# A change to a kernel

A Trainium2 kernel in raw Bass for eight cores. Each change is traced through the code before it is run; then its result is given, and at the end why.

## The inputs

The reference program's inputs, by name, type and shape, before any split over the cores:

~~~text
L0_attn_x: float32 [8, 4096, 1024]
L0_attn_W_in: float32 [1024, 1024]
L0_attn_W_alpha: float32 [1024, 1024]
L0_attn_b_alpha: float32 [1024]
L0_attn_W_beta: float32 [1024, 1024]
L0_attn_b_beta: float32 [1024]
L0_attn_W_v: float32 [1024, 1024]
L0_attn_b_v: float32 [1024]
L0_attn_W_out: float32 [1024, 1024]
L0_ffn_gamma1: float32 [1024]
L0_ffn_Wq: float32 [1024, 1024]
L0_ffn_bq: float32 [1024]
L0_ffn_Wdown: float32 [1024, 64]
L0_ffn_bdown: float32 [64]
L0_ffn_Wup: float32 [64, 2048]
L0_ffn_bup: float32 [2048]
L0_ffn_Wo: float32 [1024, 1024]
L0_ffn_bo: float32 [1024]
L0_ffn_gamma2: float32 [1024]
L0_ffn_Wg: float32 [1024, 8]
L0_ffn_bg: float32 [8]
L0_ffn_We: float32 [8, 1024, 1024]
~~~

## The kernel

This version passes the check below. Parts that the changes do not touch are left out, as marked.

~~~python
import contextlib
import numpy as np
import concourse.bass as bass
import concourse.mybir as mybir
from concourse.alu_op_type import AluOpType as OP
from concourse.bass_utils import run_bass_kernel_spmd
F32 = mybir.dt.float32
BF16 = mybir.dt.bfloat16
AF = mybir.ActivationFunctionType
AX = mybir.AxisListType.X
D = 1024
NCH = 8
# ... lines 13 to 106 left out
def build_program():
# ... lines 108 to 159 left out
    bst = sb("bst", [128, 48], F32)
    bst1 = sb("bst1", [128, 48], F32)
    st1 = sb("st1", [128, 8], F32)
    st2 = sb("st2", [128, 8], F32)
    sml = sb("sml", [128, 128], F32)
    lgt = sb("lgt", [128, 32], F32)
    gex = sb("gex", [128, 32], F32)
    gat = sb("gat", [128, 48], BF16)
    gatf = sb("gatf", [128, 32], F32)
    xT = X[:, 0:4096]
    Xf = X[:, :].bitcast(F32)
    tm1 = Y[:, 4096:8192]
    stgh = [X[:, 0:4096].bitcast(F32), X[:, 4096:8192].bitcast(F32)] + [t[:, :].bitcast(F32) for t in (we[1], we[2])]
    w0s = [Y[:, 0:4096], wm[1], qt[:, 0:4096], qt[:, 4096:8192], kt[:, 0:4096], kt[:, 4096:8192], wm[2], wm[0],
           we[0], h2T, Y[:, 0:4096], wm[1], wm[2], wm[0]]
    fsl = [[Y[:, i * 2048:(i + 1) * 2048] for i in range(4)],
           [X[:, 4096:6144], X[:, 6144:8192], GB[:, 0:2048], GB[:, 2048:4096]]]
    xst = [R3[:, (2 + i) * 1024:(3 + i) * 1024] for i in range(2)]
    gtr = qt[96:108, 0:512]
    vt = R3[:, 0:2048].bitcast(BF16)
    ub = R3
    ta = [R3[:, i * 512:(i + 1) * 512] for i in range(2)]
    tb_ = [R3[:, (2 + i) * 512:(3 + i) * 512] for i in range(2)]
    tv = [R3[:, (4 + i) * 512:(5 + i) * 512] for i in range(2)]
    hb = [R3[:, (6 + i) * 512:(7 + i) * 512] for i in range(2)]
    C_BA, C_BB, C_BV, C_G1, C_G2, C_E1, C_E12, C_E2 = 0, 8, 16, 24, 32, 40, 41, 42
    L1, R1, N1 = 0, 4, 8
    L2, R2, N2 = (12, 96), (20, 104), (28, 112)
    SS, L3, RU, NB3 = 36, 40, 44, 48
    GM, GS, GR = 52, 56, 60
    MX, RS, SUMS = 64, 76, 84
    G_E1, G_S2, G_O = 0, 1024, 2048
    bk = [ctx.enter_context(nc.psum_tensor(f"bank{i}", [128, 512], F32)) for i in range(8)]
    bkb = [b[:, :].bitcast(BF16) for b in bk]
    s_c1, s_c2, s_bo = sem("s_const1"), sem("s_const2"), sem("s_bo")
    s_sw = sem("s_smallw")
    s_xb = [sem(f"s_xb{i}") for i in range(NB)]
    s_ld = [sem(f"s_ld{i}") for i in range(4)]
    s_ce = [sem(f"s_ce{i}") for i in range(NEU)]
    s_fl = [sem(f"s_fl{i}") for i in range(2)]
    s_tf = [sem(f"s_tf{i}") for i in range(4)]
    c_cm = sem("c_cm")
    s_x = [sem(f"s_x{i}") for i in range(2)]
    s_xl = [sem(f"s_xl{i}") for i in range(2)]
    s_xq = [sem(f"s_xq{i}") for i in range(NB)]
    s_o = [sem(f"s_o{i}") for i in range(2)]
    s_cv = [sem(f"s_cv{i}") for i in range(NMU)]
    s_wm = [sem(f"s_wm{i}") for i in range(NM)]
    s_we = [sem(f"s_we{i}") for i in range(NE)]
    p_t1, p_win, p_abv, p_wout = sem("p_t1"), sem("p_win"), sem("p_abv"), sem("p_wout")
    p_t2, p_wdn, p_wup, p_wq = sem("p_t2"), sem("p_wdn"), sem("p_wup"), sem("p_wq")
    p_s, p_ptv, p_o, p_wo = sem("p_s"), sem("p_ptv"), sem("p_o"), sem("p_wo")
    p_t3, p_gate, p_ec = sem("p_t3"), sem("p_gate"), sem("p_ec")
    a_xp, a_abv, a_sh, a_ln2, a_h = sem("a_xp"), sem("a_abv"), sem("a_sh"), sem("a_ln2"), sem("a_h")
    a_z, a_q, a_vv, a_p, a_o = sem("a_z"), sem("a_q"), sem("a_vv"), sem("a_p"), sem("a_o")
    a_r3, a_h2, a_ge, a_l1, a_l1a = sem("a_r3"), sem("a_h2"), sem("a_ge"), sem("a_l1"), sem("a_l1a")
    v_set, v_t1, v_sc, v_g, v_x1 = sem("v_set"), sem("v_t1"), sem("v_sc"), sem("v_g"), sem("v_x1")
    v_st2, v_nm2, v_t2, v_k, v_vd = sem("v_st2"), sem("v_nm2"), sem("v_t2"), sem("v_k"), sem("v_vd")
    v_mx, v_rs, v_ptv, v_o, v_u = sem("v_mx"), sem("v_rs"), sem("v_ptv"), sem("v_o"), sem("v_u")
    v_nb3, v_t3, v_gm, v_gt = sem("v_nb3"), sem("v_t3"), sem("v_gm"), sem("v_gt")
    v_st1, v_nm1, v_ev, v_xu = sem("v_st1"), sem("v_nm1"), sem("v_ev"), sem("v_xu")
    v_pr, v_gtc, v_ec = sem("v_pr"), sem("v_gtc"), sem("v_ec")
    p_gt, s_gw, s_gb, a_u = sem("p_gt"), sem("s_gw"), sem("s_gb"), sem("a_u")
    g_set, g_pn, v_fm = sem("g_set"), sem("g_pn"), sem("v_fm")
    s_t1, s_t2, s_wd, g_wd = sem("s_t1"), sem("s_t2"), sem("s_wd"), sem("g_wd")
    def opair(j, hl, r):
        return bk[4 + j % 2][64 * r:64 * r + 64, :].rearrange(
            "p (k r l u i) -> p k r l u i", k=2, r=2, l=2, i=8)[:, :, r, hl]
    def orow(t, j, hl, r):
        oT = tm if t == 0 else F1
        return oT[64 * hl:64 * hl + 64, :].rearrange(
            "p (u j k r i) -> p k u j r i", u=8, j=16, k=2, i=8)[:, :, :, j, r]
    def gate_bank(t):
        return bk[6 if 0 < t < NT - 1 else 2]
    def n_banks(tau):
        return 2 if tau < W0 else 4
    def plain_bank(tau, k):
        return bk[(6, 7, 0, 1)[k % n_banks(tau)]]
    def gt_bank(t):
        return bkb[7 if t < NT - 1 else 3]
# ... lines 240 to 246 stand in the diff
        sync.dma_start(out=idb[:, :], in_=idb_d).then_inc(s_c1, 16)
        for b in range(NB):
            sync.dma_start(out=xs[0][:, b * D:(b + 1) * D],
                           in_=xin[b * 128:(b + 1) * 128, :]).then_inc(s_xb[b], 16)
        def wb(u):
            sync.wait_ge(c_cm, 2 * u + 2)
            sync.dma_start(out=wscr[u * 128:(u + 1) * 128, :], in_=w0s[u][:, 0:4096]).then_inc(s_cv[u], 16)
        def load_m(idx):
            if idx < 2 * NMU or idx >= NT * NMU:
                return
            u = idx % NMU
            if idx < 2 * NMU + NM:
                sync.wait_ge(s_cv[11 + idx - 2 * NMU], 16)
            if idx < 3 * NMU:
                sync.wait_ge(s_cv[u], 16)
            sync.dma_start(out=wm[idx % NM][:, :],
                           in_=wscr[u * 128:(u + 1) * 128, :]).then_inc(s_wm[idx % NM], 16)
        def load_e(idx):
            if idx >= ubase(NT):
                return
            tau, u, form = split_unit(idx)
            if idx == 0:
                sync.wait_ge(p_wout, 16)
                sync.wait_ge(s_cv[8], 16)
            elif idx < NE:
                sync.wait_ge(c_cm, 2 * NMU)
            if idx < NEU:
                sync.wait_ge(s_ce[idx], 16)
            if form is not None and tau == W0:
                sync.wait_ge(s_tf[form], 48)
            u += NMU
            sync.dma_start(out=we[idx % NE][:, :],
                           in_=wscr[u * 128:(u + 1) * 128, :]).then_inc(s_we[idx % NE], 16)
        def load_x(t):
            sl = t % 2
            if t >= 2:
                sync.wait_ge(s_o[sl], 64 * (t // 2))
            sync.dma_start(out=xs[sl][:, :].rearrange("p (b f) -> p b f", f=D),
                           in_=xin[t * TT:(t + 1) * TT, :].rearrange("(b p) f -> p b f", p=128)
                           ).then_inc(s_x[sl], 16)
        def load_xl(t, b):
            if b >= 2:
                sync.wait_ge(a_l1a, t * 4 + b - 1)
            sync.dma_start(out=xst[b % 2], in_=xin[t * TT + b * 128:t * TT + (b + 1) * 128, :]
                           ).then_inc(s_xl[b % 2], 16)
        done = [0]
        def store(tau, b):
            sync.dma_start(out=xout[tau * TT + b * 128:tau * TT + (b + 1) * 128, :],
                           in_=xs[tau % 2][:, b * D:(b + 1) * D]).then_inc(s_o[tau % 2], 16)
        def ec(t, n):
            tau = t - 1
            for _ in range(n):
                p = done[0]
                done[0] += 1
                k = p - pbase(tau)
                if k % 4 == 3 if k < n_plain(tau) else k % 2 == 1:
                    sync.wait_ge(p_ec, p + 1)
                    load_e(unit_of(tau, k) + NE)
                if tau < W0:
                    if k >= NPL - 4:
                        sync.wait_ge(v_ec, p + 1)
                        store(tau, k % 4)
                    continue
                if p == pos(tau, 5, 4):
                    sync.wait_ge(v_ev, ev_count(tau, 4, 1))
                    store(tau, 2)
                    store(tau, 3)
                if k == npieces(tau) - 1:
                    for tb in range(2):
                        sync.wait_ge(v_ev, ev_count(tau, 6, tb))
                        store(tau, tb)
        sync.wait_ge(s_xb[2], 16)
        load_x(1)
        sync.wait_ge(c_cm, 20)
        for u in range(12):
            wb(u)
        for u in range(2, 6):
            sync.wait_ge(s_cv[u], 16)
        sync.wait_ge(p_abv, 24 + 16)
        sync.dma_start(out=qt[64:72, :], in_=qm_d).then_inc(s_c2, 16)
# ... lines 327 to 538 left out
    def pe_prog(pe):
# ... lines 540 to 557 left out
        def ec_block(tau, k):
# ... lines 559 to 570 left out
            elif new and i > 1:
# ... lines 572 to 603 left out
        def t1(t, parts):
            for p in parts:
# ... lines 606 to 609 left out
                bb = bkb[6 + p % 2 if t == 1 else p]
# ... lines 611 to 616 left out
        def win(t):
            xin_t = (F1, tm, X)[min(t, 2)]
            for mc in range(NCH):
# ... lines 620 to 638 left out
                if t >= 2 and mc == 5:
                    t3(t - 1)
        def abv(t):
            for ci in range(24):
# ... lines 643 to 659 left out
                                   start=(kc == 0), stop=(kc == NCH - 1))
                mm.then_inc(p_abv, 1)
                if t >= 2 and ci == 1:
                    gate(t - 1)
                if t - 1 >= W0:
                    if ci == 6:
                        gate_t(t - 1)
                if t == 0:
                    if ci == 8:
                        t1(1, (0, 1))
                    if ci == 14:
                        t1(1, (2, 3))
                if t == 1:
                    if ci == 14:
                        t2(0, (0, 1))
                    if ci == 20:
                        t2(0, (2, 3))
                    if ci == 23:
                        wdn(0)
        def wout(t, u):
            w = wait_m(t, 8 + u % 2)
            tb = u // 2
            if u == 0:
                pe.wait_ge(v_g, t * 8 + 8)
            if t == 1:
                b = bk[6 + u % 2]
                if u >= 2:
                    pe.wait_ge(v_x1, t * 8 + u - 1)
            else:
                b = bk[u % 4]
                if u >= 4:
                    pe.wait_ge(v_x1, t * 8 + u - 3)
            for kc in range(NCH):
                mm = pe.matmul(b[:, :], F1[:, kc * 512 + tb * 128:kc * 512 + (tb + 1) * 128],
                               w[:, kc * 512:(kc + 1) * 512],
                               start=(kc == 0), stop=(kc == NCH - 1))
            mm.then_inc(p_wout, 1)
        def t2(t, parts):
            h = F1 if t == 1 else tm
            for p in parts:
                if p == 0:
                    pe.wait_ge(a_h, t * 4 + 4)
                    if t == 1:
                        pe.wait_ge(v_o, 16)
                        pe.wait_ge(a_o, 16)
                if t == 0:
                    bb = bkb[6 + p % 2]
                    if p >= 2:
                        pe.wait_ge(v_t2, 2 * p - 2)
                else:
                    bb = bkb[(4, 5, 0, 1)[p]]
                for q in range(2):
                    for b in range(NB):
                        kc = 2 * p + q
                        mm = pe.transpose(bb[:, q * 512 + b * 128:q * 512 + (b + 1) * 128],
                                          h[:, b * D + kc * 128:b * D + (kc + 1) * 128], idb[:, :])
                mm.then_inc(p_t2, 1)
        def wdn(t):
            hT = tm1 if t == 0 else F2
            if t == 0:
                pe.wait_ge(s_sw, 32)
                pe.wait_ge(g_wd, 1)
            if t >= 2:
                pe.wait_ge(s_t2, 64 * (t - 1))
            for kc in range(NCH):
                if t == 1 or t == 0 and kc >= 5:
                    pe.wait_ge(v_t2, t * 8 + kc + 1)
                elif t == 0 and kc == 0:
                    pe.wait_ge(v_t2, 6)
                mm = pe.matmul(bk[6 if t < 2 else 2][:, :], wdnb[:, kc * 128:(kc + 1) * 128],
                               hT[:, kc * 512:(kc + 1) * 512],
                               start=(kc == 0), stop=(kc == NCH - 1))
            mm.then_inc(p_wdn, 1)
        def wq(t):
            hT = tm1 if t == 0 else F2
            if t == 0:
                pe.wait_ge(a_abv, 48 - 3)
            for mc in range(NCH + 1):
                if mc < NCH:
                    if mc % 4 == 0:
                        w = wait_m(t, 10 + mc // 4)
                    if mc >= 2:
                        pe.wait_ge(a_q, t * 8 + mc - 1)
                    for kc in range(NCH):
                        mm = pe.matmul(bk[mc % 2][:, :],
                                       w[:, (mc % 4) * 1024 + kc * 128:(mc % 4) * 1024 + (kc + 1) * 128],
# ... lines 746 to 752 stand in the diff
                        pe.wait_ge(a_z, t + 1)
                        if t == 0:
                            pe.wait_ge(a_abv, 48)
                    if hd == 3 and t == 1:
                        pe.wait_ge(v_gm, 1)
                    if hd >= 4:
                        pe.wait_ge(v_k, t * 16 + hd - 3)
                        if hd % 2 == 0:
                            pe.wait_ge(a_vv, t * 8 + (hd - 4) // 2 + 1)
                        else:
                            pe.wait_ge(v_vd, t * 8 + (hd - 4) // 2 + 1)
                    r0 = 64 * (hd % 2)
                    pe.matmul(bk[(3, 4, 5, 2)[hd % 4]][:, :], wupb[r0:r0 + 64, (hd // 2) * 128:(hd // 2 + 1) * 128],
                              zb[r0:r0 + 64, :], start=True, stop=True).then_inc(p_wup, 1)
                if t >= 1 and mc in (2, 5):
                    ec(t, 1)
        def score(t, j):
            if j == 0:
                pe.wait_ge(a_q, t * 8 + 8)
                pe.wait_ge(v_k, t * 16 + 16)
                if t == 0:
                    pe.wait_ge(s_c2, 48)
            if j >= 2:
                pe.wait_ge(a_p, t * 16 + j - 1)
            for g in range(4):
                gg = j * 4 + g
                mm = pe.matmul(bk[j % 2][:, g * 128:(g + 1) * 128],
                               qt[0:72, gg * 128:(gg + 1) * 128],
                               kt[0:72, gg * 128:(gg + 1) * 128], start=True, stop=True)
            mm.then_inc(p_s, 1)
        def pv(t, j):
            pe.wait_ge(v_ptv, t * 16 + j + 1)
            if j >= 2:
                pe.wait_ge(v_o, t * 16 + j - 1)
                pe.wait_ge(a_o, t * 16 + j - 1)
            bo = bk[4 + j % 2]
            for g in range(4):
                mm = pe.matmul(bo[:, g * 128:(g + 1) * 128],
                               ptv[j % 2][:, 512 + (g // 2) * 128:512 + (g // 2 + 1) * 128],
                               ptv[j % 2][:, g * 128:(g + 1) * 128], start=True, stop=True)
            mm.then_inc(p_o, 1)
        def att(t):
            if t >= 1:
                ec(t, n_s0(t)[0])
            score(t, 0)
            if t >= 1:
                ec(t, n_s0(t)[1])
            score(t, 1)
            if t >= 1:
                ec(t, n_s0(t)[2])
            for j in range(16):
                if j + 2 < 16:
                    score(t, j + 2)
                if t >= 1:
                    ec(t, n_att(t)[j][0])
                if j >= 1:
                    pv(t, j - 1)
                if j == 0:
                    pe.wait_ge(a_vv, t * 8 + 8)
                    pe.wait_ge(v_vd, t * 8 + 8)
                if j >= 2:
                    pe.wait_ge(v_ptv, t * 16 + j - 1)
                pe.wait_ge(g_pn, t * 16 + j + 1)
                bb = bkb[2 + j % 2]
                for p in range(2):
                    pe.transpose(bb[:, 512 + p * 128:512 + (p + 1) * 128],
                                 vt[:, (2 * j + p) * 128:(2 * j + p + 1) * 128], idb[:, :])
                for g in range(4):
                    mm = pe.transpose(bb[:, g * 128:(g + 1) * 128],
                                      pb[j % 3][:, g * 128:(g + 1) * 128], idb[:, :])
                mm.then_inc(p_ptv, 1)
                if t >= 1:
                    ec(t, n_att(t)[j][1])
                elif j < 8:
                    wout(1, j)
            pv(t, 15)
        def wo(t):
            oT = tm if t == 0 else F1
            w0 = wait_m(t, 12)
            w1 = wait_m(t, 13)
            for u in range(8):
                tb, half = u // 2, u % 2
                if u == 0:
                    pe.wait_ge(v_o, t * 16 + 16)
                    pe.wait_ge(a_o, t * 16 + 16)
                if t == 0 and u in (2, 3):
                    pe.wait_ge(v_t2, 10 + 2 * u)
                if u >= 4:
                    pe.wait_ge(v_u, t * 8 + u - 3)
                for kc in range(NCH):
                    mm = pe.matmul(bk[(u + 2) % 4][:, :],
                                   oT[:, kc * 512 + tb * 128:kc * 512 + (tb + 1) * 128],
                                   (w1 if half else w0)[:, kc * 512:(kc + 1) * 512],
                                   start=(kc == 0), stop=(kc == NCH - 1))
                mm.then_inc(p_wo, 1)
        def t3(t):
            for p in range(4):
                if p == 0:
                    pe.wait_ge(a_h2, t * 4 + 4)
                bb = t3bank(t, p)
                h2 = F1 if t == 0 else F2
                for q in range(2):
                    for b in range(NB):
                        kc = 2 * p + q
                        mm = pe.transpose(bb[:, q * 512 + b * 128:q * 512 + (b + 1) * 128],
                                          h2[:, b * D + kc * 128:b * D + (kc + 1) * 128], idb[:, :])
                mm.then_inc(p_t3, 1)
        def gate(t):
            pe.wait_ge(v_t3, t * 8 + 8)
            for b in range(NB):
                for kc in range(NCH):
                    mm = pe.matmul(gate_bank(t)[:, b * 8:(b + 1) * 8],
                                   h2T[:, kc * 512 + b * 128:kc * 512 + (b + 1) * 128],
                                   wgb[:, kc * 8:(kc + 1) * 8],
                                   start=(kc == 0), stop=(kc == NCH - 1))
            mm.then_inc(p_gate, 1)
        pe.wait_ge(s_c1, 48)
        t1(0, range(4))
        win(0)
        abv(0)
        win(1)
        for u in range(8):
            wout(0, u)
        abv(1)
        wq(0)
        att(0)
# ... lines 879 to 886 stand in the diff
                ec(t, n_abv(t))
                for u in range(8):
                    wout(t, u)
                ec(t, n_t2(t))
                wdn(t)
            wq(t)
            att(t)
            ec(t, n_wo(t))
            wo(t)
            if t + 1 < NT:
                win(t + 1)
        ec(NT - 1, n_end(NT - 1))
        t3(NT - 1)
        ec(NT, 2)
        gate(NT - 1)
        ec(NT, 2)
        gate_t(NT - 1)
        ec(NT, npieces(NT - 1) - 4)
    def act_prog(s):
        def load_set(i):
            s.add_instruction(mybir.InstLoadActFuncSet(
                name=nc.get_next_instruction_name(), act_func_set_id=i, ins=[], outs=[]))
        def ln1_rstd(t):
            s.wait_ge(v_st1, t + 1 if t < 2 else t + 7)
            s.activation(out=sml[:, L1:L1 + 4],
                         in_=st1[:, :].rearrange("p (b k) -> p k b", k=2)[:, 1, :],
                         func=AF.Ln, bias=cpf[:, C_E1:C_E1 + 1])
            s.drain()
            s.activation(out=sml[:, R1:R1 + 4], in_=sml[:, L1:L1 + 4], func=AF.Exp,
                         scale=-0.5).then_inc(a_l1, 1)
        def ln1_app(t, b):
            if b == 0:
                s.wait_ge(v_nm1, t + 1)
                if t == 1:
                    s.wait_ge(p_t1, 4)
            s.activation(out=tm1[:, b * D:(b + 1) * D], in_=xs[t][:, b * D:(b + 1) * D],
                         func=AF.Identity, scale=sml[:, R1 + b:R1 + b + 1],
                         bias=sml[:, N1 + b:N1 + b + 1]).then_inc(a_l1a, 1)
        def ln1b_rstd(t, b):
            s.wait_ge(v_st1, 4 * t - 6 + b + 1)
            s.activation(out=sml[:, L1 + b:L1 + b + 1], in_=st1[:, 2 * b + 1:2 * b + 2],
                         func=AF.Ln, bias=cpf[:, C_E1:C_E1 + 1])
            s.drain()
            s.activation(out=sml[:, R1 + b:R1 + b + 1], in_=sml[:, L1 + b:L1 + b + 1], func=AF.Exp,
                         scale=-0.5).then_inc(a_l1, 1)
        def ln1b_app(t, b):
            s.wait_ge(v_nm1, 4 * t - 6 + b + 1 if t <= W0 + 1 else t + 7)
            if t > 2 and b == 0:
                s.wait_ge(s_t2, 64 * (t - 2))
            s.activation(out=tm[:, b * D:(b + 1) * D], in_=xst[b % 2],
                         func=AF.Identity, scale=sml[:, R1 + b:R1 + b + 1],
                         bias=sml[:, N1 + b:N1 + b + 1]).then_inc(a_l1a, 1)
        def win(t, mcs=range(NCH)):
            for mc in mcs:
                s.wait_ge(p_win, t * 8 + mc + 1)
                s.activation(out=(F2 if t < 2 else tm)[:, mc * 512:(mc + 1) * 512], in_=wbank(t, mc)[:, :],
                             func=AF.Silu).then_inc(a_xp, 1)
                if t == 0 and mc == 4:
                    load_set(SET_LNE)
                    ln1_rstd(1)
                    load_set(SET_SILU)
            if t == 0:
                ln1_app(1, 0)
                ln1_app(1, 1)
        def abv(t):
            for mc in range(NCH + 1):
                if t == 0 and mc == 1:
                    ln1_app(1, 2)
                    ln1_app(1, 3)
                if t == 1 and mc == 8:
                    zev(0)
                if mc < NCH:
                    o = (mc % 2) * 3
                    if t >= 2 and mc == 0:
                        s.wait_ge(v_xu, 4 * t)
                    s.wait_ge(p_abv, t * 24 + mc * 3 + 1)
                    if mc >= 2:
                        s.wait_ge(v_g, t * 8 + mc - 1)
                    s.activation(out=ta[mc % 2], in_=bk[o][:, :], func=AF.Tanh, scale=0.5,
                                 bias=cpf[:, C_BA + mc:C_BA + mc + 1]).then_inc(a_abv, 1)
# ... lines 967 to 972 left out
                if t >= 2 and mc == 0:
                    load_set(SET_LNE)
                    gate(t - 1)
# ... lines 976 to 1025 left out
        def qv(t):
            for mc in range(NCH):
# ... lines 1028 to 1039 left out
                hd = 2 * mc
                s.wait_ge(p_wup, t * 16 + hd + 1)
# ... lines 1042 to 1045 left out
                for r in range(2):
                    vv = vt[64 * r:64 * r + 64, :].rearrange("p (g s) -> p g s", s=128)
                    o = s.activation(out=vv[:, :, hd * 8:hd * 8 + 8],
                                     in_=bk[(3, 4, 5, 2)[hd % 4]][64:128, :]
                                     .rearrange("p (g r i) -> p g r i", r=2, i=8)[:, :, r, :],
                                     func=AF.Identity, bias=cph[64 * r:64 * r + 64, 32 + hd:33 + hd])
# ... lines 1052 to 1084 left out
        def ln3_first():
            n2 = N2[0]
            for b in range(NB + 1):
                if b < NB:
                    s.wait_ge(v_u, 2 * b + 2)
# ... lines 1090 to 1102 left out
        def ln3_rstd(t, b):
            n2 = N2[t % 2]
            s.wait_ge(v_u, t * 8 + 2 * b + 2)
# ... lines 1106 to 1133 left out
        def gate(t):
            s.wait_ge(v_gm, t + 1)
            for b in range(NB):
                r = s.activation(out=gex[:, b * 8:(b + 1) * 8], in_=lgt[:, b * 8:(b + 1) * 8], func=AF.Exp,
                                 bias=sml[:, GM + b:GM + b + 1], accum_out=sml[:, GS + b:GS + b + 1])
            r.then_inc(a_ge, 1)
# ... lines 1140 to 1159 left out
        gate(0)
# ... lines 1161 to 1177 left out
        gate(NT - 1)
        u_copy(NT - 1, 0)
        u_copy(NT - 1, 1)
    def dve_prog(v):
# ... lines 1182 to 1190 left out
        def prep(tau, k):
            for op, sl in preps(tau, k):
# ... lines 1193 to 1200 left out
                elif op == "S1":
# ... lines 1202 to 1204 left out
                elif op == "S2":
# ... lines 1206 to 1208 left out
                elif op == "A22":
                    v.wait_ge(p_ec, pos(tau, 2, sl) + 1)
                    o = v.tensor_tensor(xk3, rows(1, tb), gcol(G_O + pr * 512 + 256, tb), OP.mult)
                elif op == "S3":
                    v.wait_ge(p_ec, pos(tau, 3, sl) + 1)
                    o = v.tensor_tensor(xk, xk, yk, OP.subtract)
                elif op == "A12":
# ... lines 1216 to 1232 left out
        def fm(n):
            for _ in range(n):
# ... lines 1235 to 1240 left out
                elif i == 1:
                    o = v.tensor_tensor(e1, e1, e0, OP.subtract)
                elif i == 2:
# ... lines 1244 to 1261 left out
        def ec(t, n):
# ... lines 1263 to 1265 left out
            for _ in range(n):
# ... lines 1267 to 1269 left out
                if k < n_plain(tau):
# ... lines 1271 to 1273 left out
                    continue
# ... lines 1275 to 1277 left out
                if sl >= 6:
# ... lines 1279 to 1287 left out
                    elif i == 1:
# ... lines 1289 to 1292 left out
                    elif i == 2:
                        add(c4[:, :, 512:D], twice(bank))
                    elif i == 4:
# ... lines 1296 to 1307 left out
        def ln1_bn(t, u):
# ... lines 1309 to 1312 left out
            elif u == 0:
# ... lines 1314 to 1340 left out
        def t1(t, parts):
            for p in parts:
                v.wait_ge(p_t1, t * 4 + p + 1)
                v.tensor_copy((tm if t == 1 else F1)[:, p * 1024:(p + 1) * 1024],
                              bkb[6 + p % 2 if t == 1 else p]).then_inc(v_t1, 1)
# ... lines 1346 to 1412 left out
        def t2(t, kcs):
            hT = tm1 if t == 0 else F2
            for kc in kcs:
                if kc % 2 == 0:
                    v.wait_ge(p_t2, t * 4 + kc // 2 + 1)
                bb = bkb[(6, 7, 6, 7)[kc // 2] if t == 0 else (4, 5, 0, 1)[kc // 2]]
                v.tensor_copy(hT[:, kc * 512:(kc + 1) * 512],
                              bb[:, (kc % 2) * 512:(kc % 2 + 1) * 512]).then_inc(v_t2, 1)
        def kv(t):
            for hd in range(16):
                v.wait_ge(p_wup, t * 16 + hd + 1)
                if t == 0 and hd == 0:
                    v.wait_ge(s_cv[4], 16)
                    v.wait_ge(s_cv[5], 16)
                b = bk[(3, 4, 5, 2)[hd % 4]]
                k3 = kt[0:64, :].rearrange("p (g s) -> p g s", s=128)
                v.tensor_scalar_add(k3[:, :, hd * 8:hd * 8 + 8],
                                    b[0:64, :].rearrange("p (g i) -> p g i", i=8),
                                    cph[0:64, 16 + hd:17 + hd]).then_inc(v_k, 1)
                if hd == 1 and t == 0:
                    v.wait_ge(v_g, 16)
                if hd == 1 and t == 1:
                    v.wait_ge(v_xu, 4)
                if hd % 2 == 1:
                    for r in range(2):
                        vv = vt[64 * r:64 * r + 64, :].rearrange("p (g s) -> p g s", s=128)
                        o = v.tensor_scalar_add(vv[:, :, hd * 8:hd * 8 + 8],
                                                b[64:128, :].rearrange("p (g r i) -> p g r i", r=2, i=8)[:, :, r, :],
                                                cph[64 * r:64 * r + 64, 32 + hd:33 + hd])
                    o.then_inc(v_vd, 1)
                if hd in (5, 11):
# ... lines 1444 to 1460 left out
        def att(t):
# ... lines 1462 to 1467 left out
            for j in range(16):
# ... lines 1469 to 1476 left out
                v.tensor_copy(ptv[j % 2][:, :], bkb[2 + j % 2][:, 0:768]).then_inc(v_ptv, 1)
# ... lines 1478 to 1486 left out
                elif t > W0 and t + 1 < NT:
                    if j == 1:
                        ln1_nm(t + 1)
                elif t <= W0 and j < 12:
# ... lines 1491 to 1498 left out
        def wo(t):
            x1, r2 = xs[t % 2], R2[t % 2]
            for u in range(8):
# ... lines 1502 to 1508 left out
                v.tensor_tensor(ub[:, sl], ub[:, sl], bob[:, (u % 2) * 512:(u % 2 + 1) * 512],
                                OP.add).then_inc(v_u, 1)
# ... lines 1511 to 1523 left out
        def t3(t):
            for kc in range(NCH):
                if kc % 2 == 0:
                    v.wait_ge(p_t3, t * 4 + kc // 2 + 1)
                if t == 0 and kc == 0:
                    v.wait_ge(s_cv[9], 16)
                bb = t3bank(t, kc // 2)
                v.tensor_scalar_mul(h2T[:, kc * 512:(kc + 1) * 512],
                                    bb[:, (kc % 2) * 512:(kc % 2 + 1) * 512],
                                    cpf[:, C_G2 + kc:C_G2 + kc + 1]).then_inc(v_t3, 1)
        def gate(t):
            v.wait_ge(p_gate, t + 1)
            if t == 0:
                v.wait_ge(s_c2, 48)
            v.tensor_tensor(lgt[:, :], gate_bank(t)[:, 0:32], bgb[:, :], OP.add)
            v.drain()
            v.tensor_reduce(sml[:, GM:GM + 4], lgt[:, :].rearrange("p (b e) -> p b e", e=8),
                            axis=AX, op=OP.max, negate=True).then_inc(v_gm, 1)
# ... lines 1542 to 1585 left out
        t3(0)
        gate(0)
        xu(0, range(2, NB))
        gates(0)
        for t in range(1, NT):
            if t >= 2:
                gate(t - 1)
# ... lines 1593 to 1623 left out
            if t < NT - 1:
                t3(t)
        ec(NT - 1, n_end(NT - 1))
        t3(NT - 1)
        gate(NT - 1)
# ... lines 1629 to 1706 left out
~~~

## The check

Each version is built for the chip and then run in the instruction-level simulator with its race detector on. The run must end, and the outputs must be finite and agree with the reference within bounds. A version can fail by a data race, a semaphore race, a deadlock, NaN or inf, wrong values, a read of memory that it has not written, or a refusal by the build. The simulator fills memory that was never written with NaN and refuses most reads of bytes that still belong to an earlier tile.

## Change 1, to the kernel above

~~~diff
--- before.py
+++ after.py
@@ -240,7 +240,7 @@
     def wbank(t, mc):
         return bk[(4 + mc % 2, 6 + mc % 2, (6, 7, 4, 5)[mc % 4])[min(t, 2)]]
     def t3bank(t, p):
-        return bkb[(4, 5, 0, 1)[p] if t == 0 else p]
+        return bkb[(4, 5, 7, 2)[p] if t == 0 else p]
     def sp_prog(sync):
         sync.dma_start(out=cpf[:, :], in_=cpf_d).then_inc(s_c1, 16)
         sync.dma_start(out=cph[:, :], in_=cph_d).then_inc(s_c1, 16)
@@ -746,7 +746,12 @@
                                        hT[:, kc * 512:(kc + 1) * 512],
                                        start=(kc == 0), stop=(kc == NCH - 1))
                     mm.then_inc(p_wq, 1)
-                for hd in (2 * mc, 2 * mc + 1):
+                if t == 1 and mc == 0:
+                    continue
+                if t == 1 and mc == 1:
+                    t3(0)
+                    gate(0)
+                for hd in (range(4) if t == 1 and mc == 1 else (2 * mc, 2 * mc + 1)):
                     if hd >= 16:
                         continue
                     if hd == 0:
@@ -879,8 +884,6 @@
         t2(1, range(4))
         wo(0)
         wdn(1)
-        t3(0)
-        gate(0)
         for t in range(1, NT):
             if t >= 2:
                 abv(t)
~~~

### Trace

1. Hunks in order.
 - `t3bank`: for t == 0, parts p = 2, 3 move from banks 0, 1 to banks 7, 2. PE and DVE both call this function.
 - `wq`: for t == 1, mc 0 skips its `hd` pair. mc 1 runs `t3(0)`, `gate(0)`, then `hd` 0 to 3 in banks 3, 4, 5, 2.
 - PE main line: `t3(0)` and `gate(0)` are removed between `wdn(1)` and the t loop.

2. Waits that leave with the removed block. `t3(0)` begins with `pe.wait_ge(a_h2, t * 4 + 4)`, that is a_h2 >= 4. `gate(0)` begins with `pe.wait_ge(v_t3, t * 8 + 8)`. Both now stand after the matmuls of mc 0 and mc 1 in `wq(1)`. Whatever those matmuls relied on must now be found elsewhere.

3. New PE sequence: `t2(1)`, `wo(0)`, `wdn(1)`, then `wq(1)` (the t = 1 pass skips `abv`). The banks of `wo(0)` are `bk[(u + 2) % 4]`: u = 0..7 gives 2, 3, 0, 1, 2, 3, 0, 1. Waits: u = 4 needs v_u >= 1, u = 5 needs 2, u = 6 needs 3, u = 7 needs 4. So when u = 7 is issued, only the reads of u = 0..3 are known done. Sums 6 and 7 lie in banks 0 and 1, and the DVE announces them with v_u = 7 and 8.

4. Does `wdn(1)` wait for v_u by another path? It writes bank 6 and waits `v_t2` from 9 to 16. `wo(0)` already waits `v_t2, 10 + 2 * u` at u = 2 and 3, so 14 and 16. All of `wdn(1)`'s thresholds were therefore passed before u = 3, and they say nothing about v_u 7.

5. Now `wq(1)`, mc = 0: `mc % 4 == 0` calls `wait_m(1, 10)`. The a_q wait starts only at mc >= 2, and the a_abv wait is for t == 0. The matmuls then go to `bk[mc % 2]` = bank 0 with start at kc = 0. mc = 1 goes to bank 1 with no wait at all. The body of `wait_m` is left out. Unit index 24 lies below `2 * NMU`, where `load_m` returns without a load, so no s_wm increment is issued there for it; the weight tile of unit 10 is `Y[:, 0:4096]`. A weight wait concerns that tile.

6. Could the DVE read of bank 0 be ordered otherwise? DVE `wo` ends each u with `OP.add).then_inc(v_u, 1)`, and PE's own bank reuse in `wo` treats v_u as the release. Its bank-reading lines are left out, but the four-bank cycle with v_u >= u - 3 fixes that meaning. PE executing later matmuls gives no order against a VectorE read: the Trainium skill says engines run in parallel and synchronize only through semaphores. In the old order a_h2 >= 4 stood here; ACT's `ln3_first` waits `v_u, 2 * b + 2`, up to 8 at b = 3, which covered banks 0 and 1.

7. So PE's write to bank 0 in `wq(1)`, mc 0, has no printed wait tying it to v_u >= 7; likewise bank 1 and v_u >= 8. `wdn(1)`'s eight matmuls give time, not order. The PSUM page of the Trainium skill makes a TensorE write meeting a VectorE read in the same bank and quadrant a collision, and the start flag would overwrite the sum.

8. The moved banks: could bank 7 for p = 2 hold unread data? `wout(1)` u = 7 left a sum there, read by DVE under v_x1. `wo`'s p_wo path follows it in DVE's queue, and a_h2 >= 4 rests on v_u 8. Bank 2 for p = 3 held `wo` u = 4, covered by the same wait. Both close on a_h2.

9. `gate(0)` writes `gate_bank(0)`, bank 2, after v_t3 >= 8, so part p = 3 has been read. `hd` 3 writes bank 2 after `v_gm` >= 1, after the DVE's logits read. `hd` 1 and 2 use banks 4 and 5, covered by v_t3 >= 8.

10. Is there a cycle? `t3(0)` needs a_h2, which needs v_u from `wo(0)`, already issued. DVE runs `t3(0)`, `gate(0)` before its t loop. The mc = 2 wait a_q >= 9 needs p_wq 9, issued by then. No cycle appears in the printed lines.

11. The moved transposes are guarded, but the two projections that now precede them lost the a_h2 wait that freed banks 0 and 1. The unordered pair exists on every schedule; wrong values would need a late DVE read as well. The forecast is a PSUM data race between `wq(1)` and the DVE's read of the `wo(0)` sums.

Verdict before the run: it fails with a data race (chance of passing: 10 in 100).

### Result

The version failed with a data race.

~~~text
PsumBankConflict: PSUM bank conflict (core 0): DVE READ(bank0) and the earlier PE WRITE(bank0) both use PSUM bank 0, partitions 0-31, and nothing orders them: the earlier instruction is PE instruction #1156 and engine DVE is only synchronized with PE instructions through #1136.
Prior Instruction I-2866 :  PE Matmult out=[dt.float32@bank0_set:[[512, 128], [1, 512]]] in=[dt.bfloat16@F2_set+1536:[[4096, 128], [1, 512]], dt.bfloat16@Y_set+384:[[8192, 128], [1, 128]]] start_tensor_calc=False stop_tensor_calc=False tile_size=(128, 128) tile_position=(0, 0) 
Current Instruction I-17174 : DVE TensorScalarPtr out=[dt.float32@R3_set+3072:[[4096, 128], [1, 512]]] in=[dt.float32@xs0_set+3072:[[4096, 128], [1, 512]], dt.float32@sml_set+23:[[128, 128], [1, 1]], dt.float32@bank0_set:[[512, 128], [1, 512]]] op0=AluOpType.mult reverse0=False op1=AluOpType.add reverse1=False apply_transpose=False is_tensor_scalar_addr=False is_scalar_tensor_tensor=True is_tensor_tensor_scan=False negate_second_output=False 
~~~

## Trying a fix

Step 7 found it. PE I-2866, #1156, is `wq(1)`, mc 0, kc 3 (`Y_set+384`), writing bank 0; DVE I-17174 reads sum u = 6 (`R3_set+3072`) there, synchronized only through #1136. The repair needs v_u >= 7 before mc 0 and 8 before mc 1.

~~~diff
--- before.py
+++ after.py
@@ -741,4 +741,6 @@
                     if mc >= 2:
                         pe.wait_ge(a_q, t * 8 + mc - 1)
+                    elif t == 1:
+                        pe.wait_ge(v_u, 7 + mc)
                     for kc in range(NCH):
                         mm = pe.matmul(bk[mc % 2][:, :],
~~~

The new waits order the DVE reads of u = 6 and 7 before the first writes to banks 0 and 1. From PE, DVE needs only `wo(0)` matmuls already issued, and the old a_h2 wait rested on the same counts, so no cycle should arise. Banks 7 and 2 remain covered by a_h2. The remaining risk is a left-out wait that took p_wq or p_wup as proof of the earlier `t3(0)`; that seems unlikely. Chance of passing: 87 in 100.

The patched version passed the check.

The pass confirms that v_u >= 7 and 8 order `wq(1)`'s first writes after the DVE's reads, with no deadlock; the patched version was not run on a chip. The patch cures the fault and keeps the whole change. The matmuls of mc 0 may still run beside the DVE's read of sum 7, which lies in bank 1. Bank 1's wait was not tested alone. The forecast's weighing of p_wq and p_wup waits rested on left-out lines.

## Why change 1 failed

A TensorE write and a VectorE read of one bank and quadrant need an order, by the PSUM page of the Trainium skill. Before the change `pe.wait_ge(a_h2, t * 4 + 4)` gave it, since ACT's `ln3_first` had waited for all eight sums. On a chip the result may be wrong: a collision can return wrong data, and a projection that lands before the read overwrites the sum.

The trace in hindsight. Steps 5 to 7 decided it, and they hold. Step 7's bank 1 pair is not named by the message, but the patched version waits for it too. The pass also supports steps 8 to 10 in the simulator, since the patched version keeps the moved banks 7 and 2 and the new place of `t3(0)` and `gate(0)`. Steps 5, 6, 8 and 10 leaned partly on left-out lines: the body of `wait_m`, the bank read in DVE `wo`, the DVE's order between the `wout` and `wo` sums, and ACT's increments of `a_h2` and `a_q`.

To carry over. When a block of PE work is moved later, list the waits at its head and check each matmul that now precedes them, bank by bank, for the reader's release that those waits had implied.
